# A change to a kernel

A Trainium2 kernel in raw Bass. Each change is traced through the code before it is run; then its result is given, and at the end why.

## The inputs

From the reference program:

~~~python
kernel_name = 'mk_decoder_preln_d2_seqx_r8_11ed19'
~~~

The reference program's inputs, by name, type and shape:

~~~text
x: float32 [8, 256, 128]
ctx_1024: float32 [8, 256, 128]
L0_attn_Wp: float32 [128, 384]
L0_attn_bp: float32 [384]
L0_attn_Wu: float32 [128, 128]
L0_attn_bu: float32 [128]
L0_attn_Wo: float32 [128, 128]
L0_attn_bo: float32 [128]
L0_xattn_igate_kernel: float32 [384, 4]
L0_xattn_igate_bias: float32 [4]
L0_xattn_fgate_kernel: float32 [384, 4]
L0_xattn_fgate_bias: float32 [4]
L0_xattn_rms_scale: float32 [32]
L0_ffn_waff: float32 [8, 128]
L0_ffn_W1: float32 [8, 128, 512]
L0_ffn_b1: float32 [8, 512]
L0_ffn_W2: float32 [8, 512, 128]
L0_ffn_b2: float32 [8, 128]
L0_ffn_affinity_threshold: float32 []
L1_attn_Wg: float32 [128, 128]
L1_attn_bg: float32 [128]
L1_attn_Wv: float32 [128, 128]
L1_attn_bv: float32 [128]
L1_attn_Wd: float32 [128, 128]
L1_attn_bd: float32 [128]
L1_xattn_wq: float32 [128, 128]
L1_xattn_wk: float32 [128, 128]
L1_xattn_wv: float32 [128, 128]
L1_xattn_wo: float32 [128, 128]
L1_ffn_w12: float32 [8, 512, 128]
L1_ffn_w3: float32 [8, 128, 256]
L1_ffn_gate_w: float32 [8, 128]
~~~

## The kernel

This version passes the check below. Parts that the changes do not touch are left out, as marked.

~~~python
import itertools
from contextlib import ExitStack
import numpy as np
import concourse.bass as bass
from concourse import mybir
F32 = mybir.dt.float32
BF16 = mybir.dt.bfloat16
I32 = mybir.dt.int32
ALU = mybir.AluOpType
ACT = mybir.ActivationFunctionType
AX = mybir.AxisListType
B, S, D = 8, 256, 128
P = 128
T = B * S // P
C = 4
CT = T // C
CW = CT * P
BC = CW // S
NH = 4
HD = D // NH
R = B * NH
E = 8
FK = 4
GH = 2
NA = 16
AD = 8
NP = B * NA
# ... lines 28 to 31 left out
OG = P // OW
SETS = -(-NP // 3)
# ... lines 34 to 39 left out
C_SLOTS = T + E - 1
C_GROUPS = -(-C_SLOTS // CT)
# ... lines 42 to 54 stand in the diff
                        ("gq", 8), ("gk", 8), ("gv", 8), ("gbias", 1), ("thr", 1), ("rms", HD), ("bo", D),
                        ("waffT", E), ("gateT", E), ("b2", D), ("prio", E), ("one_row", 1), ("half", 2)):
        COLS[name] = (at, width)
        at += width
    return at
# ... lines 60 to 67 stand in the diff
        def sb(name, shape, dt=F32):
            return es.enter_context(nc.sbuf_tensor(name, shape, dt))
# ... lines 70 to 76 stand in the diff
        ctxT = sb("ctxT", [P, T * P])
        ones = sb("ones", [P, P])
# ... lines 79 to 95 left out
        offset = sb("offset", [P, T])
        power = sb("power", [P, 2])
        scan_room = sb("scan_room", [P, 5, 2 * CW])
        gate, tnh, decay, drive, state = (scan_room[:, i, :].rearrange("p (n c) -> p n c", n=2) for i in range(5))
        zpad = sb("zpad", [P, 2, 68 * B])
        gkv = sb("gkv", [P, 8])
        sel_room = sb("sel_room", [P, R * P])
# ... lines 103 to 126 left out
        w_room = sb("w_room", [P, 2 * E * FK * P])
        w1 = w_room[:, 0:E * FK * P].rearrange("p (e f) -> p e f", e=E)
        w2 = w_room[:, E * FK * P:].rearrange("p (e k d) -> p e k d", e=E, k=FK)
        h_room = sb("h_room", [P, 2 * FK * CW])
# ... lines 131 to 142 left out
        rden = sb("rden", [P, T, E])
        aff = sb("aff", [P, T, E])
        amax = sb("amax", [P, T])
        eq = sb("eq", [P, T, E])
        pri = sb("pri", [P, T, E])
        pm = sb("pm", [P, T])
        oh = sb("oh", [P, T, E])
# ... lines 150 to 159 left out
        disp = sb("disp", [P, T, E])
        ndisp = sb("ndisp", [P, T, E])
        sums = scan_room[:, 4, :]
        size = sb("size", [P, E])
        tiles_of = sb("tiles_of", [P, E])
        tile_end = sb("tile_end", [P, E])
        shift = sb("shift", [P, E])
        row_of = sb("row_of", [P, T])
        position = sb("position", [P, E])
        gap = sb("gap", [P, E])
        to_row = sb("to_row", [P, T], I32)
        from_row = sb("from_row", [P, T], I32)
        passed = sums[:, 4 * E * T:4 * E * T + MAX_SLOTS * E].rearrange("p (n e) -> p n e", e=E)
        expert_f = sb("expert_f", [P, MAX_SLOTS])
# ... lines 174 to 179 stand in the diff
        G0 = scan_room[:, 2, :].rearrange("p (e d) -> p e d", d=D)
        b1_now = scan_room[:, 1, 0:2 * FK].rearrange("p (n k) -> p n k", n=2)
# ... lines 182 to 190 left out
        OT = sb("OT", [P, 2, 2 * P])
# ... lines 192 to 204 stand in the diff
        f_p = sb("f_p", [P, T])
        KT = w_room[:].rearrange("p (m s) -> p m s", s=S)
        QT = [room.rearrange("p (m s) -> p m s", s=S) for room in (h_room[:], sel_room[:])]
# ... lines 208 to 214 stand in the diff
            return psum[:, first * 512:(first + n) * 512].rearrange("p (r c) -> p r c", c=512)
        v_d = nc.dram_tensor("v_rows", (B, 2, P, D), F32, kind="Internal").ap()
# ... lines 217 to 224 stand in the diff
            a, w = COLS[name]
            return small[:, a:a + w]
        def cst(name):
            a, w = CONST[name]
            return const[:, a:a + w]
        ident = cst("ident")
# ... lines 231 to 300 left out
        c_totals = sem("c_totals")
# ... lines 302 to 308 stand in the diff
        c_h = sem("c_h")
# ... lines 310 to 316 stand in the diff
        d_xn = sem("d_xn")
# ... lines 318 to 330 left out
        e_turn = sem("e_turn")
# ... lines 332 to 334 left out
        e_j = sem("e_j")
# ... lines 336 to 338 left out
        e_read = sem("e_read")
# ... lines 340 to 345 left out
        f_zero = sem("f_zero")
        f_top = sem("f_top")
        f_d = sem("f_d")
# ... lines 349 to 355 stand in the diff
        f_mul = sem("f_mul")
        f_y = sem("f_y")
        f_yc = sem("f_yc")
# ... lines 359 to 392 left out
        def batch_at(step, offset):
            for b in range(B):
                if step == last_set(NA // OG * (b + 1) - 1) + offset:
                    return b
            return None
# ... lines 398 to 414 stand in the diff
                    return h, step - behind - start
            return None
        def turn_at(step):
            for h, start in enumerate(SLOT_START):
                g, left = divmod(step - start + 3, CT)
                if step == start - 1:
                    return h, 0
                if left == 0 and 0 < g < F_GROUPS[h]:
                    return h, g
            return None
        def group_tiles(h, g):
            return g * CT, min((g + 1) * CT, F_SLOTS[h])
        ACT_LOADS = (1, 3, 5, 7)
        def region_tile(tile):
# ... lines 429 to 452 stand in the diff
        by_dve = ("t", "group", "y", "gate", "route")
        def fill_bank(f):
            return ps[6 + f % 2]
        def read_count(f):
            mine = fills[f][0] in by_dve
            return sum((kind in by_dve) == mine for kind, _ in fills[:f + 1])
        def wait_read(eng, f):
            eng.wait_ge(e_read if fills[f][0] in by_dve else e_turned, read_count(f))
        block = es.enter_context(nc.Block())
        @block.sync
        def _(sp):
# ... lines 464 to 474 left out
            sp.dma_start(sel_room[0:3 * R, 0:R * P // 2], sel_in).then_inc(s_sel, 16)
# ... lines 476 to 479 left out
            sp.dma_start(w2, w2_in).then_inc(s_w2, 16)
# ... lines 481 to 494 stand in the diff
                if n not in ACT_LOADS:
                    tile = sp.value_load(tile_of[0:1, n:n + 1], min_val=0, max_val=E * T - 1)
                    sp.dma_start(xg[:, n, :], region_tile(tile)).then_inc(slot_load[n // CT], 16)
# ... lines 498 to 500 left out
            for g in range(C_GROUPS):
                t0, t1 = group_rows(g)
                sp.wait_ge(c_yc, t1)
                sp.dma_start(y_d[t0 * P:t1 * P].rearrange("(t p) d -> p t d", p=P),
                             yg[:, g % C, 0:(t1 - t0) * P].rearrange("p (t d) -> p t d", d=D)).then_inc(slot_stored[g], 16)
            sp.wait_ge(d_add, C)
            sp.dma_start(w12, w12_in).then_inc(s_w12, 16)
# ... lines 508 to 522 stand in the diff
# ... lines 523 to 525 left out
# ... lines 526 to 539 stand in the diff
                sp.dma_start(rows[:, c * CT:(c + 1) * CT, :], X[:, c * CT:(c + 1) * CT, :]).then_inc(s_out, 16)
            sp.wait_ge(s_out, 16 * C)
        @block.gpsimd
        def _(pool):
            pool.memset(ones[:], 1.0)
# ... lines 545 to 551 stand in the diff
            pool.memset(vaug[:, :, :, HD:HD + 1], 1.0).then_inc(pool_const, 1)
            ln_count = [0]
            def rstd_of(c):
                ln_count[0] += 1
                pool.wait_ge(var_ready, ln_count[0])
                t0, t1 = c * CT, (c + 1) * CT
                pool.tensor_tensor(rstd[:, t0:t1], vareps[:, t0:t1], power[:, 0:1].to_broadcast([P, CT]), ALU.pow).then_inc(rstd_ready, 1)
# ... lines 559 to 616 left out
            def fetch_tokens(c, which):
                for t in which:
                    t += c * CT
                    pool.indirect_dma_start(out=XN[:, t, :], out_offset=None, in_=y_d,
                                            in_offset=bass.IndirectOffsetOnAxis(ap=from_row[:, t:t + 1], axis=0)).then_inc(token_back[c], 16)
            fetch_tokens(0, range(CT))
            for c in range(C):
# ... lines 624 to 629 left out
                if c + 1 < C:
# ... lines 631 to 636 stand in the diff
# ... lines 637 to 641 left out
# ... lines 642 to 664 stand in the diff
            ln_count = [0]
            def copy_xnt(layer):
                def one(c):
                    n = ln_count[0]
                    act.wait_ge(xnt_turned, n + 1)
                    act.activation(XNT[layer % 2][:, c * CW:(c + 1) * CW], ps[n % 2][:], ACT.Copy).then_inc(xnt_ready, 1)
# ... lines 671 to 831 left out
            for step in range(LAST):
# ... lines 833 to 859 left out
                if turn is not None:
                    f = fill_of["slots", turn]
                    n = FIRST_GROUP[turn[0]] + turn[1]
                    t0, t1 = group_tiles(*turn)
                    w = (t1 - t0) * P
                    act.wait_ge(e_turn, f + 1)
                    if n == 0:
                        act.wait_ge(e_j, SETS)
                    if n >= 2:
# ... lines 869 to 879 stand in the diff
                    act.wait_ge(f_h, n + 1)
                    if n >= 2:
# ... lines 882 to 887 stand in the diff
# ... lines 888 to 1056 left out
                pe.matmul(in_tile, cst("earlier"), chosen, start=True, stop=True)
# ... lines 1058 to 1246 left out
            def next_fill(kind, which):
                f = fill_of[kind, which]
                if f >= 2:
                    wait_read(pe, f - 2)
                return f
            for step in range(LAST):
# ... lines 1253 to 1303 left out
                if c is not None:
# ... lines 1305 to 1308 left out
                    last.then_inc(e_turn, 1)
                c = chunk_at(step, AT_GATE)
                if c is not None:
                    f = next_fill("gate", c)
                    wait_read(pe, fill_of["norm", c])
                    for i in range(CT):
# ... lines 1315 to 1337 stand in the diff
                slot = slots_at(step)
                if slot is not None:
                    h, m = slot
                    n = FIRST_SLOT[h] + m
                    wait_read(pe, fill_of["slots", (h, m // CT)])
                    pe.wait_ge(f_w, n + 1)
                    if n == 0:
                        pe.wait_ge(e_max, SETS)
# ... lines 1346 to 1351 left out
                slot = slots_at(step, 1)
# ... lines 1353 to 1368 stand in the diff
        def _(dve):
            chain = [0]
            ln_count = [0]
            def link(ins):
                chain[0] += 1
                ins.then_inc(dve_seq, 1)
                dve.wait_ge(dve_seq, chain[0])
# ... lines 1376 to 1481 left out
            dve.tensor_copy(position[:], cst("region"))
# ... lines 1483 to 1501 left out
            def first_max(dst, scores, best, tiles=slice(0, T)):
                n = tiles.stop - tiles.start
                link(dve.tensor_tensor(eq[:, tiles], scores[:, tiles], best[:, tiles].unsqueeze(2).to_broadcast([P, n, E]), ALU.is_equal))
                link(dve.tensor_tensor(pri[:, tiles], eq[:, tiles], col("prio").unsqueeze(1).to_broadcast([P, n, E]), ALU.mult))
                link(dve.tensor_reduce(pm[:, tiles], pri[:, tiles], AX.X, ALU.max))
                return dve.tensor_tensor(dst[:, tiles], pri[:, tiles], pm[:, tiles].unsqueeze(2).to_broadcast([P, n, E]), ALU.is_equal)
            def chunk_tiles(c):
                return slice(c * CT, (c + 1) * CT)
# ... lines 1510 to 1525 left out
            def places_room():
                total, running, over, place = (sums[:, k * E * T:k * E * T + E * CT] for k in range(4))
                total, running, over = (a.rearrange("p (e t) -> p e t", e=E) for a in (total, running, over))
                return total, running, over, place.rearrange("p (t e) -> p t e", e=E)
# ... lines 1530 to 1598 left out
# ... lines 1599 to 1621 stand in the diff
                link(dve.tensor_reduce(expert_f[:, 0:n], passed[:, 0:n], AX.X, ALU.add))
                link(dve.tensor_scalar(expert_f[:, 0:n], expert_f[:, 0:n], float(E - 1), None, ALU.min))
                return dve.tensor_copy(dst, expert_f[:, 0:n])
            over = sums[:, 2 * E * T:3 * E * T].rearrange("p (e t) -> p e t", e=E)
            link(dve.tensor_tensor(size[:], position[:], cst("region"), ALU.subtract))
            link(dve.tensor_tensor(over, size[:].unsqueeze(2).to_broadcast([P, E, T]),
                                   cst("tile_sizes").unsqueeze(1).to_broadcast([P, E, T]), ALU.is_gt))
# ... lines 1629 to 1635 left out
            link(dve.tensor_tensor(expert_f[:, 0:C_SLOTS], expert_f[:, 0:C_SLOTS], cst("slot")[:, 0:C_SLOTS], ALU.add))
# ... lines 1637 to 1647 left out
                dve.scalar_tensor_tensor(out=cj[:, 0, lo], in0=row[:, lo], scalar=own, in1=cst("before")[:, m:m + S][:, lo],
                                         op0=ALU.is_ge, op1=ALU.mult, accum_out=cnt[:, 0, t:t + 1])
                dve.scalar_tensor_tensor(out=cj[:, 1, hi], in0=row[:, hi], scalar=own, in1=cst("after")[:, m:m + S][:, hi],
                                         op0=ALU.is_gt, op1=ALU.mult, accum_out=cnt[:, 1, t:t + 1]).then_inc(c_cnt, 1)
# ... lines 1652 to 1677 left out
            link(dve.scalar_tensor_tensor(out=shift[:], in0=shift[:], scalar=float(P), in1=cst("region"), op0=ALU.mult, op1=ALU.subtract))
# ... lines 1679 to 1760 left out
# ... lines 1761 to 1799 stand in the diff
                    dve.wait_ge(e_i, SETS)
                if n >= 2:
                    dve.wait_ge(f_h, n - 1)
                dve.tensor_copy(w12_now[:, n % 2, :], w12[:, bass.ds(e, 1), :].rearrange("p a f -> p (a f)")).then_inc(f_w, 1)
            def best_of(u):
                n0, n = 3 * u, len(problems_of(u))
                at = n0 % (RING * OG)
                return n, first_max_of[:].rearrange("p (x w) -> p x w", w=OW)[:, at:at + n, :]
            for step in range(LAST):
# ... lines 1809 to 1858 left out
                if c is not None:
# ... lines 1860 to 1872 stand in the diff
                            f_weights(SLOT_START.index(start), m)
                slot = slots_at(step)
                if slot is not None:
# ... lines 1876 to 1878 left out
                    if n >= 2:
                        dve.wait_ge(f_y, n - 1)
                    dve.tensor_tensor(f_hS[:, n % 2, GH:, :], ps[n % 2][:, GH * P:].rearrange("p (k c) -> p k c", k=GH),
# ... lines 1882 to 1902 stand in the diff
def _constants():
    c = np.zeros((P, NCONST), np.float32)
    i = np.arange(P)
    c[:, 0:P] = np.eye(P, dtype=np.float32)
# ... lines 1907 to 1913 stand in the diff
    for h in range(2):
        before = (s[None, :] < (h * P + i)[:, None]).astype(np.float32)
# ... lines 1916 to 1941 left out
        put(name, np.concatenate([gi[n], gf[n]], axis=1))
# ... lines 1943 to 1952 left out
    rows = np.arange(3 * R)[:, None, None] % R
# ... lines 1954 to 1982 left out
~~~

## The check

Each version is built for the chip and then run in the instruction-level simulator with its race detector on. The run must end, and the outputs must be finite and agree with the reference within bounds. A version can fail by a data race, a semaphore race, a deadlock, NaN or inf, wrong values, a read of memory that it has not written, or a refusal by the build. The simulator fills memory that was never written with NaN and refuses most reads of bytes that still belong to an earlier tile.

## Change 1, to the kernel above

~~~diff
--- before.py
+++ after.py
@@ -42,13 +42,16 @@
 REGION = T * P
 RANKS_FIRST, RANKS_BETWEEN = 5, 3
 TOP = 2
-PARTS = (range(0, T - 2 * CT), range(T - 2 * CT, T - CT), range(T - CT, T))
 SLOT_DELAY = 2
-F_SLOTS = [TOP * len(part) + E - 1 for part in PARTS]
+FULL = [max(0, TOP * CT * (c + 1) - (E - 1)) for c in range(1, C - 1)]
+F_SLOTS = [FULL[0], FULL[1] - FULL[0], TOP * T + E - 1 - FULL[1]]
+PHASES = len(F_SLOTS)
 F_GROUPS = [-(-n // CT) for n in F_SLOTS]
-FIRST_SLOT = [sum(F_SLOTS[:p]) for p in range(len(PARTS) + 1)]
-FIRST_GROUP = [sum(F_GROUPS[:p]) for p in range(len(PARTS) + 1)]
+FIRST_SLOT = [sum(F_SLOTS[:p]) for p in range(PHASES + 1)]
+FIRST_GROUP = [sum(F_GROUPS[:p]) for p in range(PHASES + 1)]
 MAX_SLOTS = max([C_SLOTS] + F_SLOTS)
+SLOTS_2 = sum(F_SLOTS)
+CARRY = D + 2
 def _pack_columns():
     at = 0
     for name, width in (("bw", 1), ("bk", 1), ("bu", 1), ("bg", 1), ("bv", 1), ("bd", 1), ("b1", E * FK),
@@ -60,8 +63,9 @@
 NCOLS = _pack_columns()
 CONST = {"ident": (0, P), "neg_ji": (P, P), "neg_ij": (2 * P, P), "before": (3 * P, 2 * S), "after": (3 * P + 2 * S, 2 * S),
          "earlier": (3 * P + 4 * S, P), "tile_sizes": (4 * P + 4 * S, T),
-         "slot": (4 * P + 4 * S + T, MAX_SLOTS), "region": (4 * P + 4 * S + T + MAX_SLOTS, E)}
-NCONST = CONST["region"][0] + E
+         "slot": (4 * P + 4 * S + T, MAX_SLOTS), "region": (4 * P + 4 * S + T + MAX_SLOTS, E),
+         "token": (4 * P + 4 * S + T + MAX_SLOTS + E, T), "spare": (4 * P + 4 * S + 2 * T + MAX_SLOTS + E, SLOTS_2)}
+NCONST = CONST["spare"][0] + SLOTS_2
 def build(nc, x, ctx_in, ctxT_in, small_in, const_in, wp_in, wu_in, wo_in, w1_in, w2_in, lw_in, aw_in, sel_in, w12_in, w3_in, out):
     es = ExitStack()
     with es:
@@ -70,7 +74,8 @@
         def sem(name):
             return es.enter_context(nc.semaphore(name))
         X = sb("X", [P, T, D])
-        XN = sb("XN", [P, T, D])
+        XN_room = sb("XN", [P, T, CARRY])
+        XN = XN_room[:, :, 0:D]
         XNT = [sb(f"XNT{i}", [P, T * P]) for i in range(2)]
         small = sb("small", [P, NCOLS])
         const = sb("const", [P, NCONST])
@@ -174,6 +179,11 @@
         expert_of = sb("expert_of", [P, C_SLOTS], I32)
         tile_of = sb("tile_of", [P, C_SLOTS], I32)
         f_expert_of = sb("f_expert_of", [P, FIRST_SLOT[-1]], I32)
+        f_tile_of = sb("f_tile_of", [P, SLOTS_2], I32)
+        f_prio = sb("f_prio", [P, SLOTS_2])
+        f_dest_f = sb("f_dest_f", [P, CT])
+        f_dest_row = sb("f_dest_row", [P, SLOTS_2], I32)
+        done = sb("done", [P, E])
         f_row = sb("f_row", [P, T])
         f_rows = sb("f_rows", [P, TOP, T], I32)
         w1_now = scan_room[:, 0, :].rearrange("p (n f) -> p n f", n=2)
@@ -192,13 +202,13 @@
         w12 = scan_room[:, 0:4, :].rearrange("p a (n c) -> p (a n) c", n=2)
         w3 = ctxT[:].rearrange("p (e k d) -> p e k d", e=E, k=GH)
         f_p2 = sb("f_p2", [P, T])
-        f_xg = [XNT[1][:].rearrange("p (t d) -> p t d", d=P), h_room[:, T * P:].rearrange("p (t d) -> p t d", d=P),
-                w_room[:, 0:2 * T * P].rearrange("p (t d) -> p t d", d=P)]
+        f_xg = [room.rearrange("p (t d) -> p t d", d=CARRY)
+                for room in (XNT[1][:, 0:F_SLOTS[0] * CARRY], h_room[:, T * P:T * P + F_SLOTS[1] * CARRY], w_room[:, 0:F_SLOTS[2] * CARRY])]
         f_hS = h_room[:, 8 * P:8 * P + 4 * GH * P].rearrange("p (n k c) -> p n k c", n=2, k=2 * GH)
         f_xgT = sel_room[:, 0:2 * CW].rearrange("p (n c) -> p n c", n=2)
         w12_now = sel_room[:, 2 * CW:4 * CW].rearrange("p (n f) -> p n f", n=2)
-        f_yg = sel_room[:, 4 * CW:8 * CW].rearrange("p (n c) -> p n c", n=4)
-        f_back_rows = w_room[:, E * FK * P:].rearrange("p (j t d) -> p j t d", j=TOP, d=P)
+        f_yg = sel_room[:, 4 * CW:8 * CW].rearrange("p (n d) -> p n d", d=D)
+        f_back_rows = w_room[:, E * FK * P:].rearrange("p (t j d) -> p t j d", j=TOP, d=D)
         f_m2 = sb("f_m2", [P, T])
         f_z = sb("f_z", [P, T])
         f_e = sb("f_e", [P, T])
@@ -208,7 +218,6 @@
         QM = sb("QM", [P, AHEAD, S])
         Va = v_room[:, 0:2 * NP * (AD + 1)].rearrange("p (n d) -> p n d", d=AD + 1)
         OV = sb("OV", [P, 2, S])
-        zero_row = OV[:, 0, 0:P]
         psum = es.enter_context(nc.psum_tensor("bank", [P, 8 * 512], F32))
         ps = [psum[:, i * 512:(i + 1) * 512] for i in range(8)]
         def banks(first, n):
@@ -217,8 +226,8 @@
         o_d = nc.dram_tensor("o_rows", (T, P, D), F32, kind="Internal").ap()
         xg_d = nc.dram_tensor("slot_rows", (E * REGION, D), F32, kind="Internal").ap()
         y_d = nc.dram_tensor("slot_outputs", (C_SLOTS * P, D), F32, kind="Internal").ap()
-        f_xg_d = [nc.dram_tensor(f"part_rows{h}", (F_SLOTS[h] * P, D), F32, kind="Internal").ap() for h in range(len(PARTS))]
-        f_y_d = [nc.dram_tensor(f"part_outputs{h}", (F_SLOTS[h] * P, D), F32, kind="Internal").ap() for h in range(len(PARTS))]
+        f_xg_d = nc.dram_tensor("expert_rows", (E * REGION, CARRY), F32, kind="Internal").ap()
+        f_y_d = nc.dram_tensor("token_outputs", (SLOTS_2 * P + TOP * T * P, D), F32, kind="Internal").ap()
         def problems(rows):
             return rows.rearrange("i p (g d) -> (i p g) d", d=AD).rearrange("(n p) d -> p n d", p=P)
         def col(name):
@@ -302,7 +311,7 @@
         c_rows = sem("c_rows")
         c_expert = sem("c_expert")
         c_sent = sem("c_sent")
-        slot_load = [sem(f"slot_load{g}") for g in range(max([C_GROUPS] + F_GROUPS))]
+        slot_load = [sem(f"slot_load{g}") for g in range(C_GROUPS)]
         c_xt = sem("c_xt")
         c_xtc = sem("c_xtc")
         c_w = sem("c_w")
@@ -310,7 +319,7 @@
         c_act = sem("c_act")
         c_y = sem("c_y")
         c_yc = sem("c_yc")
-        slot_stored = [sem(f"slot_stored{g}") for g in range(max([C_GROUPS] + F_GROUPS))]
+        slot_stored = [sem(f"slot_stored{g}") for g in range(C_GROUPS)]
         token_back = [sem(f"token_back{c}") for c in range(C)]
         c_acc = sem("c_acc")
         d_proj = sem("d_proj")
@@ -349,7 +358,11 @@
         f_ex = sem("f_ex")
         f_sorted = sem("f_sorted")
         f_expert = sem("f_expert")
-        f_sent = [sem(f"f_sent{h}") for h in range(len(PARTS))]
+        f_sent = [sem(f"f_sent{c}") for c in range(C)]
+        f_load = slot_load + [sem(f"f_load{n}") for n in range(C_GROUPS, FIRST_GROUP[-1])]
+        f_dest = sem("f_dest")
+        f_out = sem("f_out")
+        f_back = slot_stored
         f_w = sem("f_w")
         f_h = sem("f_h")
         f_silu = sem("f_silu")
@@ -398,17 +411,14 @@
         AT_T, AT_J, AT_PV, AT_GROUP = 2, 5, 6, 7
         AT_OUT, AT_Y = 13, 14
         AT_STATS, AT_NORM, AT_XT, AT_GATE = AT_Y + 1, AT_Y + 2, AT_Y + 3, AT_Y + 4
-        AT_TOP, AT_PLACE, AT_SEND = AT_Y + 5, AT_Y + 6, AT_Y + 7
-        SLOT_START = [SETS + AT_PV + SLOT_DELAY + FIRST_SLOT[h] + h for h in range(len(PARTS))]
-        LAST = SLOT_START[-1] + F_SLOTS[-1] + 1
+        AT_TOP, AT_PLACE, AT_SEND, AT_TABLE = AT_Y + 5, AT_Y + 6, AT_Y + 7, AT_Y + 7
+        OUT_BEHIND = 6
+        SLOT_START = [SETS + AT_PV + SLOT_DELAY + FIRST_SLOT[h] + h for h in range(PHASES)]
+        LATE_CHUNK = 2
+        LAST = SLOT_START[-1] + F_SLOTS[-1] + OUT_BEHIND
         def chunk_at(step, offset):
             b = batch_at(step, offset)
             return b // BC if b is not None and b % BC == BC - 1 else None
-        def part_at(step, offset):
-            for h, part in enumerate(PARTS):
-                if batch_at(step, offset) == part.stop * P // S - 1:
-                    return h
-            return None
         def slots_at(step, behind=0):
             for h, start in enumerate(SLOT_START):
                 if 0 <= step - behind - start < F_SLOTS[h]:
@@ -429,24 +439,26 @@
             return xg_d.rearrange("(t p) d -> p t d", p=P)[:, bass.ds(tile, 1), :].rearrange("p t d -> p (t d)")
         def c_group_size(g):
             return min(CT, C_SLOTS - g * CT)
-        def loads_of(h, g):
-            return 1 + sum(g < n for n in F_GROUPS[:h]) + (c_group_size(g) if g < C_GROUPS else 0)
-        def stores_of(h, g):
-            return 1 + sum(g < n for n in F_GROUPS[:h]) + (g < C_GROUPS)
         def part_and_group(n):
-            h = max(h for h in range(len(PARTS)) if FIRST_GROUP[h] <= n)
+            h = max(h for h in range(PHASES) if FIRST_GROUP[h] <= n)
             return h, n - FIRST_GROUP[h]
         def slot_rows_of(h, g):
             t0, t1 = group_tiles(h, g)
-            if h > 0:
-                t0, t1 = t0 + FIRST_SLOT[h] - F_SLOTS[0], t1 + FIRST_SLOT[h] - F_SLOTS[0]
-                return f_xg[2][:, t0:t1, :]
-            return f_xg[0][:, t0:t1, :] if t0 < T else f_xg[1][:, t0 - T:t1 - T, :]
+            return f_xg[h][:, t0:t1, :]
+        def loads_of(h, g):
+            n = FIRST_GROUP[h] + g
+            t0, t1 = group_tiles(h, g)
+            return (c_group_size(n) if n < C_GROUPS else 0) + t1 - t0
+        def expert_tile(tile):
+            return f_xg_d.rearrange("(t p) d -> p t d", p=P)[:, bass.ds(tile, 1), :].rearrange("p t d -> p (t d)")
+        def outputs_of(c):
+            first = SLOTS_2 * P + TOP * c * CT * P
+            return f_y_d[first:first + TOP * CT * P].rearrange("(t p j) d -> p t j d", p=P, j=TOP)
         fills = []
         for step in range(LAST):
             for kind, which in (("t", slot_at(step, AT_T)), ("pv", slot_at(step, AT_PV)), ("group", slot_at(step, AT_GROUP)),
                                 ("out", batch_at(step, AT_OUT)), ("y", batch_at(step, AT_Y)), ("norm", chunk_at(step, AT_XT)),
-                                ("gate", chunk_at(step, AT_GATE)), ("route", part_at(step, AT_PLACE)), ("slots", turn_at(step))):
+                                ("gate", chunk_at(step, AT_GATE)), ("route", chunk_at(step, AT_PLACE)), ("slots", turn_at(step))):
                 if which is not None:
                     fills.append((kind, which))
         fill_of = {f: n for n, f in enumerate(fills)}
@@ -481,14 +493,14 @@
             sp.wait_ge(pool_const, 1)
             sp.dma_start(xg_d.rearrange("(p k m) d -> p k (m d)", p=P, m=AHEAD * S // D),
                          QM[:].rearrange("p a s -> p (a s)").unsqueeze(1).to_broadcast([P, E * REGION * D // (P * AHEAD * S), AHEAD * S])).then_inc(c_zero, 16)
-            for h in range(len(PARTS)):
-                sp.dma_start(f_xg_d[h].rearrange("(t p) d -> p t d", p=P), zero_row.unsqueeze(1).to_broadcast([P, F_SLOTS[h], P])).then_inc(f_zero, 16)
             sp.dma_start(lw[:], lw_in).then_inc(s_lw, 16)
             def group_rows(g):
                 return g * CT, min((g + 1) * CT, C_SLOTS)
             for b in range(B):
                 sp.wait_ge(e_kvc, b + 1)
                 sp.dma_start(v_d[b].rearrange("i p d -> p i d"), v_tm[:, b]).then_inc(e_kvd, 16)
+            sp.dma_start(f_xg_d.rearrange("(p k m) d -> p k (m d)", p=P, m=4),
+                         QM[:].rearrange("p a s -> p (a s)")[:, 0:4 * CARRY].unsqueeze(1).to_broadcast([P, E * REGION // (4 * P), 4 * CARRY])).then_inc(f_zero, 16)
             sp.wait_ge(c_sent, 16 * T)
             sp.wait_ge(c_expert, 1)
             for n in range(C_SLOTS):
@@ -508,15 +520,14 @@
             sp.wait_ge(e_kt, 4 * C)
             sp.dma_start(w3, w3_in).then_inc(s_w3, 16)
             def load_slots(h):
-                sp.wait_ge(f_sent[h], 16 * TOP * len(PARTS[h]))
-                if h == 0:
-                    sp.wait_ge(e_j, SETS // 2 + 1)
-                else:
-                    sp.wait_ge(e_j, SETS)
-                    sp.wait_ge(e_turn, fill_of["slots", (h - 1, F_GROUPS[h - 1] - 1)] + 1)
-                for g in range(F_GROUPS[h]):
-                    t0, t1 = group_tiles(h, g)
-                    sp.dma_start(slot_rows_of(h, g), f_xg_d[h][t0 * P:t1 * P].rearrange("(t p) d -> p t d", p=P)).then_inc(slot_load[g], 16)
+                for c in range(C)[(0 if h == 0 else h + 1):h + 2]:
+                    sp.wait_ge(f_sent[c], 16 * TOP * CT)
+                sp.wait_ge(f_expert, h + 1)
+                sp.wait_ge(e_j, SETS // 2 + 1 if h < 2 else SETS)
+                for m in range(F_SLOTS[h]):
+                    n = FIRST_SLOT[h] + m
+                    tile = sp.value_load(f_tile_of[0:1, n:n + 1], min_val=0, max_val=E * T - 1)
+                    sp.dma_start(f_xg[h][:, m, :], expert_tile(tile)).then_inc(f_load[FIRST_GROUP[h] + m // CT], 16)
             for b in range(B):
                 if b == B - 1:
                     load_slots(0)
@@ -526,14 +537,11 @@
                 if b >= 2:
                     sp.wait_ge(e_turn, fill_of["out", b - 2] + 1)
                 sp.dma_start(Otm[:, b % 2], o_d[2 * b:2 * b + 2].rearrange("i p d -> p i d")).then_inc(e_ot[b % 2], 16)
-            for n in range(FIRST_GROUP[-1]):
-                if n + 2 in FIRST_GROUP[1:-1]:
-                    load_slots(FIRST_GROUP.index(n + 2))
-                h, g = part_and_group(n)
-                t0, t1 = group_tiles(h, g)
-                sp.wait_ge(f_yc, n + 1)
-                sp.dma_start(f_y_d[h][t0 * P:t1 * P].rearrange("(t p) d -> p t d", p=P),
-                             f_yg[:, n % 4, 0:(t1 - t0) * P].rearrange("p (t d) -> p t d", d=D)).then_inc(slot_stored[g], 16)
+            for h in range(1, PHASES):
+                load_slots(h)
+            sp.wait_ge(f_out, 16 * SLOTS_2)
+            for c in range(0, C, 2):
+                sp.dma_start(f_back_rows[:, c * CT:(c + 1) * CT], outputs_of(c)).then_inc(f_back[c], 16)
             rows = out.rearrange("(t p) d -> p t d", p=P)
             for c in range(C):
                 sp.wait_ge(f_acc, c + 1)
@@ -545,7 +553,6 @@
             pool.memset(power[:, 0:1], -0.5)
             pool.memset(power[:, 1:2], 0.5).then_inc(pool_seq, 1)
             pool.memset(zpad[:], 0.0)
-            pool.memset(zero_row, 0.0)
             pool.memset(QM[:], 0.0)
             pool.memset(first_max_of[:], 0.0)
             pool.memset(v_room[:, T * NH * (HD + 1):T * NH * (HD + 1) + HW], 0.0)
@@ -631,6 +638,15 @@
                     fetch_tokens(c + 1, range(CT - 1, CT))
             for c in range(C):
                 rstd_of(c)
+            def send_twice(c, i):
+                t = c * CT + i
+                if c == 0 and i == 0:
+                    pool.wait_ge(f_zero, 16)
+                if i == 0:
+                    pool.wait_ge(f_sorted, c + 1)
+                for j in range(TOP):
+                    pool.indirect_dma_start(out=f_xg_d, out_offset=bass.IndirectOffsetOnAxis(ap=f_rows[:, j, t:t + 1], axis=0),
+                                            in_=XN_room[:, t, :], in_offset=None).then_inc(f_sent[c], 16)
             for step in range(LAST):
                 v = set_at(step, AT_J)
                 if v is not None:
@@ -642,23 +658,22 @@
                 c = chunk_at(step, AT_STATS)
                 if c is not None:
                     rstd_of(c)
-                for i in range(T):
-                    h = part_at(step, AT_SEND + i)
-                    if h is not None and i < len(PARTS[h]):
-                        if i == 0:
-                            pool.wait_ge(f_zero, 16 * len(PARTS))
-                            pool.wait_ge(f_sorted, h + 1)
-                        t = PARTS[h].start + i
-                        for j in range(TOP):
-                            pool.indirect_dma_start(out=f_xg_d[h], out_offset=bass.IndirectOffsetOnAxis(ap=f_rows[:, j, t:t + 1], axis=0),
-                                                    in_=XN[:, t, :], in_offset=None).then_inc(f_sent[h], 16)
-            for h, part in enumerate(PARTS):
-                for g in range(F_GROUPS[h]):
-                    pool.wait_ge(slot_stored[g], 16 * stores_of(h, g))
-                for t in part:
-                    for j in range(TOP):
-                        pool.indirect_dma_start(out=f_back_rows[:, j, t, :], out_offset=None, in_=f_y_d[h],
-                                                in_offset=bass.IndirectOffsetOnAxis(ap=f_rows[:, j, t:t + 1], axis=0)).then_inc(token_back[t // CT], 16)
+                for i in range(CT):
+                    c = chunk_at(step, AT_SEND + i)
+                    if c is not None and c < LATE_CHUNK:
+                        send_twice(c, i)
+                c = chunk_at(step, AT_SEND)
+                if c is not None and c >= LATE_CHUNK:
+                    for i in range(CT):
+                        send_twice(c, i)
+                slot = slots_at(step, OUT_BEHIND)
+                if slot is not None:
+                    h, m = slot
+                    n = FIRST_SLOT[h] + m
+                    pool.wait_ge(f_dest, FIRST_GROUP[h] + m // CT + 1)
+                    pool.wait_ge(f_yc, n + 1)
+                    pool.indirect_dma_start(out=f_y_d, out_offset=bass.IndirectOffsetOnAxis(ap=f_dest_row[:, n:n + 1], axis=0),
+                                            in_=f_yg[:, n % T, :], in_offset=None).then_inc(f_out, 16)
         @block.scalar
         def _(act):
             act.dma_start(small[:], small_in).then_inc(s_small, 16)
@@ -869,11 +884,6 @@
                         h, g = part_and_group(n - 2)
                         act.wait_ge(f_h, FIRST_SLOT[h] + group_tiles(h, g)[1])
                     act.activation(f_xgT[:, n % 2, 0:w], fill_bank(f)[:, 0:w], ACT.Copy).then_inc(e_turned, 1)
-                h = part_at(step, AT_TOP)
-                if h is not None:
-                    part = slice(PARTS[h].start, PARTS[h].stop)
-                    act.wait_ge(f_d, h + 1)
-                    act.activation(f_e[:, part], f_z[:, part], ACT.Exp).then_inc(f_ex, 1)
                 slot = slots_at(step)
                 if slot is not None:
                     n = FIRST_SLOT[slot[0]] + slot[1]
@@ -882,6 +892,18 @@
                         act.wait_ge(f_mul, n - 1)
                     act.activation(f_hS[:, n % 2, 0:GH, :], ps[n % 2][:, 0:GH * P].rearrange("p (k c) -> p k c", k=GH),
                                    ACT.Silu).then_inc(f_silu, 1)
+                slot = slots_at(step, 1)
+                if slot is not None:
+                    n = FIRST_SLOT[slot[0]] + slot[1]
+                    act.wait_ge(f_y, n + 1)
+                    if n >= T:
+                        act.wait_ge(f_out, 16 * (n - T + 1))
+                    act.activation(f_yg[:, n % T, :], ps[3 + n % 2][:, 0:D], ACT.Copy).then_inc(f_yc, 1)
+            act.wait_ge(f_d, C)
+            act.activation(f_e[:], f_z[:], ACT.Exp).then_inc(f_ex, 1)
+            act.wait_ge(f_out, 16 * SLOTS_2)
+            for c in range(1, C, 2):
+                act.dma_start(f_back_rows[:, c * CT:(c + 1) * CT], outputs_of(c)).then_inc(f_back[c], 16)
         @block.tensor
         def _(pe):
             ln_count = [0]
@@ -1315,23 +1337,22 @@
                         t = c * CT + i
                         last = pe.matmul(fill_bank(f)[:, i * E:(i + 1) * E], XNT[0][:, t * P:(t + 1) * P], col("gateT"), start=True, stop=True)
                     last.then_inc(e_turn, 1)
-                h = part_at(step, AT_PLACE)
-                if h is not None:
-                    f = next_fill("route", h)
-                    pe.wait_ge(f_top, h + 1)
-                    width = len(PARTS[h]) * E
-                    sent = disp[:, PARTS[h].start:PARTS[h].stop, :].rearrange("p t e -> p (t e)")
-                    pe.matmul(fill_bank(f)[:, 0:width], cst("earlier"), sent, start=True, stop=True)
-                    pe.matmul(fill_bank(f)[:, width:2 * width], ones[:], sent, start=True, stop=True).then_inc(e_turn, 1)
+                c = chunk_at(step, AT_PLACE)
+                if c is not None:
+                    f = next_fill("route", c)
+                    pe.wait_ge(f_top, c + 1)
+                    sent = disp[:, c * CT:(c + 1) * CT, :].rearrange("p t e -> p (t e)")
+                    pe.matmul(fill_bank(f)[:, 0:CT * E], cst("earlier"), sent, start=True, stop=True)
+                    pe.matmul(fill_bank(f)[:, CT * E:2 * CT * E], ones[:], sent, start=True, stop=True).then_inc(e_turn, 1)
                 turn = turn_at(step)
                 if turn is not None:
                     f = next_fill("slots", turn)
                     h, g = turn
-                    pe.wait_ge(slot_load[g], 16 * loads_of(h, g))
+                    pe.wait_ge(f_load[FIRST_GROUP[h] + g], 16 * loads_of(h, g))
                     rows = slot_rows_of(h, g)
                     t0, t1 = group_tiles(h, g)
                     for i in range(t1 - t0):
-                        last = pe.transpose(fill_bank(f)[:, i * P:(i + 1) * P], rows[:, i, :], ident)
+                        last = pe.transpose(fill_bank(f)[:, i * P:(i + 1) * P], rows[:, i, 0:D], ident)
                     last.then_inc(e_turn, 1)
                 if u is not None and u >= 2:
                     first_pass(u)
@@ -1353,16 +1374,15 @@
                 if slot is not None:
                     h, m = slot
                     n = FIRST_SLOT[h] + m
-                    group = FIRST_GROUP[h] + m // CT
                     e = pe.value_load(f_expert_of[0:1, n:n + 1], min_val=0, max_val=E - 1)
                     pe.wait_ge(f_mul, n + 1)
                     if n == 0:
                         pe.wait_ge(s_w3, 16)
                         pe.wait_ge(e_p, SETS)
-                    if m % CT == 0 and group >= 2:
-                        pe.wait_ge(f_yc, group - 1)
+                    if n >= 2:
+                        pe.wait_ge(f_yc, n - 1)
                     for k in range(GH):
-                        last = pe.matmul(ps[3 + group % 2][:, (m % CT) * P:(m % CT + 1) * P], f_hS[:, n % 2, GH + k, :], w3[:, bass.ds(e, 1), k, :],
+                        last = pe.matmul(ps[3 + n % 2][:, 0:D], f_hS[:, n % 2, GH + k, :], w3[:, bass.ds(e, 1), k, :],
                                          start=(k == 0), stop=(k == GH - 1))
                     last.then_inc(f_y, 1)
         @block.vector
@@ -1599,23 +1619,6 @@
             choose(C - 1)
             running_places(C - 1)
             region_rows(C - 1)
-            def slot_places(n, in_tile, in_all):
-                total, running, over, place = (sums[:, k * E * T:k * E * T + E * n] for k in range(4))
-                total, running, over = (a.rearrange("p (e t) -> p e t", e=E) for a in (total, running, over))
-                place = place.rearrange("p (t e) -> p t e", e=E)
-                link(dve.tensor_copy(total, in_all.rearrange("p (t e) -> p e t", e=E)))
-                link(dve.tensor_tensor_scan(running.rearrange("p e t -> p (e t)"), ones[:, 0:E * n], total.rearrange("p e t -> p (e t)"),
-                                            0.0, ALU.mult, ALU.add))
-                link(dve.tensor_tensor(running, running, total, ALU.subtract))
-                link(dve.tensor_reduce(size[:], total, AX.X, ALU.add))
-                link(dve.tensor_tensor(over, size[:].unsqueeze(2).to_broadcast([P, E, n]),
-                                       cst("tile_sizes")[:, 0:n].unsqueeze(1).to_broadcast([P, E, n]), ALU.is_gt))
-                link(dve.tensor_reduce(tiles_of[:], over, AX.X, ALU.add))
-                link(dve.tensor_tensor_scan(tile_end[:], ones[:, 0:E], tiles_of[:], 0.0, ALU.mult, ALU.add))
-                link(dve.tensor_tensor(shift[:], tile_end[:], tiles_of[:], ALU.subtract))
-                link(dve.scalar_tensor_tensor(out=shift[:], in0=shift[:], scalar=float(P), in1=running[:, :, 0], op0=ALU.mult, op1=ALU.subtract))
-                link(dve.tensor_tensor(place, in_tile.rearrange("p (t e) -> p t e", e=E), running.rearrange("p e t -> p t e"), ALU.add))
-                return place, dve.tensor_tensor(place, place, shift[:].unsqueeze(1).to_broadcast([P, n, E]), ALU.add)
             def slot_experts(n, dst):
                 link(dve.tensor_tensor(passed[:, 0:n], tile_end[:].unsqueeze(1).to_broadcast([P, n, E]),
                                        cst("slot")[:, 0:n].unsqueeze(2).to_broadcast([P, n, E]), ALU.is_le))
@@ -1761,39 +1764,85 @@
             d_norm(4, 2)
             d_norm(4, 3)
             ln_count[0] = 5 * C
-            def best_two(h):
-                part = slice(PARTS[h].start, PARTS[h].stop)
-                link(dve.tensor_reduce(amax[:, part], aff[:, part], AX.X, ALU.max))
-                link(first_max(oh, aff, amax, part))
-                link(dve.scalar_tensor_tensor(out=rden[:, part], in0=oh[:, part], scalar=-3.0e38, in1=aff[:, part], op0=ALU.mult, op1=ALU.add))
-                link(dve.tensor_reduce(f_m2[:, part], rden[:, part], AX.X, ALU.max))
-                dve.tensor_tensor(f_z[:, part], f_m2[:, part], amax[:, part], ALU.subtract).then_inc(f_d, 1)
-                link(first_max(ndisp, rden, f_m2, part))
-                dve.tensor_tensor(disp[:, part], oh[:, part], ndisp[:, part], ALU.add).then_inc(f_top, 1)
-            def route(h):
-                part = slice(PARTS[h].start, PARTS[h].stop)
-                width = len(PARTS[h]) * E
-                f = fill_of["route", h]
+            def best_two(c):
+                ts = chunk_tiles(c)
+                link(dve.tensor_reduce(amax[:, ts], aff[:, ts], AX.X, ALU.max))
+                link(first_max(oh, aff, amax, ts))
+                link(dve.tensor_copy(XN_room[:, ts, D + 1], pm[:, ts]))
+                link(dve.scalar_tensor_tensor(out=rden[:, ts], in0=oh[:, ts], scalar=-3.0e38, in1=aff[:, ts], op0=ALU.mult, op1=ALU.add))
+                link(dve.tensor_reduce(f_m2[:, ts], rden[:, ts], AX.X, ALU.max))
+                dve.tensor_tensor(f_z[:, ts], f_m2[:, ts], amax[:, ts], ALU.subtract).then_inc(f_d, 1)
+                link(first_max(ndisp, rden, f_m2, ts))
+                dve.tensor_tensor(disp[:, ts], oh[:, ts], ndisp[:, ts], ALU.add).then_inc(f_top, 1)
+            def route(c):
+                ts = chunk_tiles(c)
+                f = fill_of["route", c]
+                total, running, over, place = places_room()
+                in_tile, in_all = (fill_bank(f)[:, k * CT * E:(k + 1) * CT * E].rearrange("p (t e) -> p t e", e=E) for k in range(2))
                 dve.wait_ge(e_turn, f + 1)
-                place, last = slot_places(len(PARTS[h]), fill_bank(f)[:, 0:width], fill_bank(f)[:, width:2 * width])
-                last.then_inc(e_read, 1)
+                dve.tensor_copy(place, in_tile)
+                dve.tensor_copy(total, in_all.rearrange("p t e -> p e t")).then_inc(e_read, 1)
                 dve.wait_ge(e_read, read_count(f))
+                link(dve.tensor_tensor_scan(running.rearrange("p e t -> p (e t)"), ones[:, 0:E * CT], total.rearrange("p e t -> p (e t)"),
+                                            0.0, ALU.mult, ALU.add))
+                link(dve.tensor_tensor(running, running, total, ALU.subtract))
+                link(dve.tensor_tensor(shift[:], position[:], running[:, :, 0], ALU.subtract))
+                link(dve.tensor_reduce(size[:], total, AX.X, ALU.add))
+                link(dve.tensor_tensor(place, place, running.rearrange("p e t -> p t e"), ALU.add))
+                link(dve.tensor_tensor(place, place, shift[:].unsqueeze(1).to_broadcast([P, CT, E]), ALU.add))
                 for j, pick in enumerate((oh, ndisp)):
-                    link(dve.tensor_tensor(eq[:, part], place, pick[:, part], ALU.mult))
-                    link(dve.tensor_reduce(f_row[:, part], eq[:, part], AX.X, ALU.add))
-                    last = dve.tensor_copy(f_rows[:, j, part], f_row[:, part])
+                    link(dve.tensor_tensor(eq[:, ts], place, pick[:, ts], ALU.mult))
+                    link(dve.tensor_reduce(f_row[:, ts], eq[:, ts], AX.X, ALU.add))
+                    last = dve.tensor_copy(f_rows[:, j, ts], f_row[:, ts])
                     if j == 0:
                         link(last)
                 last.then_inc(f_sorted, 1)
-                slot_experts(F_SLOTS[h], f_expert_of[:, FIRST_SLOT[h]:FIRST_SLOT[h + 1]]).then_inc(f_expert, 1)
-                dve.wait_ge(f_ex, h + 1)
-                link(dve.tensor_scalar(f_p[:, part], f_e[:, part], 1.0, None, ALU.add))
-                link(dve.reciprocal(f_m2[:, part], f_p[:, part]))
-                link(dve.tensor_tensor(f_p2[:, part], f_e[:, part], f_m2[:, part], ALU.mult))
+                link(dve.tensor_tensor(position[:], position[:], size[:], ALU.add))
+            def slot_list(h):
+                n, mine = F_SLOTS[h], slice(FIRST_SLOT[h], FIRST_SLOT[h + 1])
+                over = sums[:, 2 * E * T:3 * E * T].rearrange("p (e t) -> p e t", e=E)
+                full_only = float(P - 1) if h < PHASES - 1 else 0.0
+                link(dve.scalar_tensor_tensor(out=size[:], in0=position[:], scalar=-full_only, in1=cst("region"), op0=ALU.add, op1=ALU.subtract))
+                link(dve.tensor_tensor(over, size[:].unsqueeze(2).to_broadcast([P, E, T]),
+                                       cst("tile_sizes").unsqueeze(1).to_broadcast([P, E, T]), ALU.is_gt))
+                link(dve.tensor_reduce(tiles_of[:], over, AX.X, ALU.add))
+                dve.tensor_scalar(gap[:], tiles_of[:], -1.0, float(T), ALU.mult, ALU.add)
+                link(dve.tensor_tensor(shift[:], tiles_of[:], done[:], ALU.subtract))
+                link(dve.tensor_tensor_scan(tile_end[:], ones[:, 0:E], shift[:], 0.0, ALU.mult, ALU.add))
+                link(slot_experts(n, f_expert_of[:, mine]))
+                link(dve.tensor_scalar(f_prio[:, mine], expert_f[:, 0:n], -1.0, float(E), ALU.mult, ALU.add))
+            def slot_tiles(h):
+                n, mine = F_SLOTS[h], slice(FIRST_SLOT[h], FIRST_SLOT[h + 1])
+                crossed = passed[:, 0:n, 0:E - 1]
+                link(dve.tensor_tensor(gap[:, 0:E - 1], gap[:, 0:E - 1], done[:, 1:E], ALU.add))
+                link(dve.tensor_tensor(crossed, crossed, gap[:, 0:E - 1].unsqueeze(1).to_broadcast([P, n, E - 1]), ALU.mult))
+                link(dve.tensor_reduce(expert_f[:, 0:n], crossed, AX.X, ALU.add))
+                link(dve.scalar_tensor_tensor(out=expert_f[:, 0:n], in0=expert_f[:, 0:n], scalar=done[:, 0:1], in1=cst("slot")[:, 0:n],
+                                              op0=ALU.add, op1=ALU.add))
+                link(dve.tensor_scalar(expert_f[:, 0:n], expert_f[:, 0:n], float(E * T - 1), None, ALU.min))
+                dve.tensor_copy(f_tile_of[:, mine], expert_f[:, 0:n]).then_inc(f_expert, 1)
+                dve.wait_ge(f_expert, h + 1)
+                if h < PHASES - 1:
+                    link(dve.tensor_tensor(size[:], tile_end[:], shift[:], ALU.subtract))
+                    link(dve.tensor_scalar(size[:], size[:], -1.0, float(n), ALU.mult, ALU.add))
+                    link(dve.scalar_tensor_tensor(out=size[:], in0=size[:], scalar=0.0, in1=shift[:], op0=ALU.max, op1=ALU.min))
+                    link(dve.tensor_tensor(done[:], done[:], size[:], ALU.add))
+            def destinations(h, g):
+                t0, t1 = group_tiles(h, g)
+                rows = slot_rows_of(h, g)
+                n0, n1 = FIRST_SLOT[h] + t0, FIRST_SLOT[h] + t1
+                dve.wait_ge(f_load[FIRST_GROUP[h] + g], 16 * loads_of(h, g))
+                dest = f_dest_f[:, 0:t1 - t0]
+                link(dve.tensor_tensor(dest, rows[:, :, D + 1], f_prio[:, n0:n1], ALU.is_equal))
+                link(dve.tensor_tensor(dest, rows[:, :, D], dest, ALU.subtract))
+                link(dve.tensor_tensor(dest, dest, cst("spare")[:, n0:n1], ALU.max))
+                dve.tensor_copy(f_dest_row[:, n0:n1], dest).then_inc(f_dest, 1)
+                dve.wait_ge(f_dest, FIRST_GROUP[h] + g + 1)
+            link(dve.tensor_copy(XN_room[:, :, D], cst("token")))
+            link(dve.tensor_copy(position[:], cst("region")))
+            link(dve.tensor_tensor(done[:], position[:], cst("region"), ALU.subtract))
             def f_weights(h, m):
                 n = FIRST_SLOT[h] + m
-                if m == 0:
-                    dve.wait_ge(f_expert, h + 1)
                 e = dve.value_load(f_expert_of[0:1, n:n + 1], min_val=0, max_val=E - 1)
                 if n == 0:
                     dve.wait_ge(s_w12, 16)
@@ -1860,13 +1909,19 @@
                     f = fill_of["gate", c]
                     dve.wait_ge(e_turn, f + 1)
                     dve.tensor_copy(aff[:, c * CT:(c + 1) * CT], fill_bank(f)[:, 0:CT * E].rearrange("p (t e) -> p t e", e=E)).then_inc(e_read, 1)
-                h = part_at(step, AT_TOP)
-                if h is not None:
-                    dve.wait_ge(e_read, read_count(fill_of["gate", PARTS[h].stop // CT - 1]))
-                    best_two(h)
-                h = part_at(step, AT_PLACE)
-                if h is not None:
-                    route(h)
+                c = chunk_at(step, AT_TOP)
+                if c is not None:
+                    dve.wait_ge(e_read, read_count(fill_of["gate", c]))
+                    best_two(c)
+                c = chunk_at(step, AT_PLACE)
+                if c is not None:
+                    route(c)
+                c = chunk_at(step, AT_TABLE)
+                if c is not None and c >= 1:
+                    slot_list(c - 1)
+                c = chunk_at(step, AT_TABLE + 1)
+                if c is not None and c >= 1:
+                    slot_tiles(c - 1)
                 for start in SLOT_START:
                     if step == start - 1:
                         for m in range(2):
@@ -1882,21 +1937,17 @@
                                       f_hS[:, n % 2, 0:GH, :], ALU.mult).then_inc(f_mul, 1)
                     if m + 2 < F_SLOTS[h]:
                         f_weights(h, m + 2)
-                slot = slots_at(step, 1)
-                if slot is not None and (slot[1] % CT == CT - 1 or slot[1] == F_SLOTS[slot[0]] - 1):
-                    h, m = slot
-                    group = FIRST_GROUP[h] + m // CT
-                    w = (m % CT + 1) * P
-                    dve.wait_ge(f_y, FIRST_SLOT[h] + m + 1)
-                    if group >= 4:
-                        h, g = part_and_group(group - 4)
-                        dve.wait_ge(slot_stored[g], 16 * stores_of(h, g))
-                    dve.tensor_copy(f_yg[:, group % 4, 0:w], ps[3 + group % 2][:, 0:w]).then_inc(f_yc, 1)
+                if slot is not None and slot[1] % CT == 0:
+                    destinations(slot[0], slot[1] // CT)
+            dve.wait_ge(f_ex, 1)
+            link(dve.tensor_scalar(f_p[:], f_e[:], 1.0, None, ALU.add))
+            link(dve.reciprocal(f_m2[:], f_p[:]))
+            link(dve.tensor_tensor(f_p2[:], f_e[:], f_m2[:], ALU.mult))
             for c in range(C):
-                dve.wait_ge(token_back[c], 16 * CT + 16 * TOP * CT)
+                dve.wait_ge(f_back[c], 16 * 2)
                 for j, weight in enumerate((f_m2, f_p2)):
                     for t in range(c * CT, (c + 1) * CT):
-                        last = dve.scalar_tensor_tensor(out=X[:, t, :], in0=f_back_rows[:, j, t, :], scalar=weight[:, t:t + 1],
+                        last = dve.scalar_tensor_tensor(out=X[:, t, :], in0=f_back_rows[:, t, j, :], scalar=weight[:, t:t + 1],
                                                         in1=X[:, t, :], op0=ALU.mult, op1=ALU.add)
                     last.then_inc((f_first, f_acc)[j], 1)
                     dve.wait_ge((f_first, f_acc)[j], c + 1)
@@ -1907,7 +1958,9 @@
     c[:, P:2 * P] = np.where(i[:, None] > i[None, :], NEG, 0.0)
     c[:, 2 * P:3 * P] = np.where(i[None, :] > i[:, None], NEG, 0.0)
     for name, values in (("earlier", i[:, None] < i[None, :]), ("tile_sizes", P * np.arange(T)[None, :]),
-                         ("slot", np.arange(MAX_SLOTS)[None, :]), ("region", REGION * np.arange(E)[None, :])):
+                         ("slot", np.arange(MAX_SLOTS)[None, :]), ("region", REGION * np.arange(E)[None, :]),
+                         ("token", SLOTS_2 * P + 1 + TOP * (P * np.arange(T)[None, :] + i[:, None])),
+                         ("spare", P * np.arange(SLOTS_2)[None, :] + i[:, None])):
         at, width = CONST[name]
         c[:, at:at + width] = values
     s = np.arange(S)
~~~

### Trace

1. Hunks in order.
- Constants: `PARTS` goes; `FULL`, `PHASES`, `SLOTS_2`, `CARRY` come; `F_SLOTS` is redefined; the `const` table gains `token` and `spare`.
- Buffers: `XN` becomes a 128-column view of the 130-column `XN_room`; new `f_tile_of`, `f_prio`, `f_dest_f`, `f_dest_row`, `done`; new layouts of `f_xg`, `f_yg` and `f_back_rows`; `zero_row` goes.
- DRAM: one `f_xg_d` by expert, one `f_y_d` by token and choice.
- Semaphores: four `f_sent`; `f_load` extends `slot_load`; `f_dest` and `f_out` are new; `f_back` is `slot_stored`.
- Schedule: slot starts, `OUT_BEHIND`, per-chunk routing.
- SP: the zero fill moves and reads `QM`; tile loads are dynamic; it fetches even result chunks.
- Pool: sends per chunk, one scatter per slot into `f_y_d`.
- ACT: copies `f_yg` from banks 3 and 4, one late Exp, fetches odd chunks.
- PE: routing per chunk, `ps[3 + n % 2]` per slot.
- DVE: `best_two`, `route`, `slot_list`, `slot_tiles`, `destinations`, final combination.

2. Constants. `T`=16, `CT`=4, `E`=8. `FULL`=[9, 17], so `F_SLOTS`=[9, 8, 22], `FIRST_SLOT`=[0, 9, 17, 39], `F_GROUPS`=[3, 2, 6] and `FIRST_GROUP`=[0, 3, 5, 11]. `C_SLOTS`=23 and `C_GROUPS`=6. After two chunks there are 16 tiles' worth of pairs, so at least 9 are full; after three, at least 17. The last phase needs at most 39-17=22. The capacities hold.

3. Regions. `f_xg[0]` takes 9*130=1170 of the 2048 columns of `XNT[1]`. `f_xg[1]` takes 2048 to 3088 of the 4096 in `h_room`, above `f_hS` at 1024 to 2048. `f_xg[2]` takes 2860 columns of `w_room`, below `f_back_rows` at 4096. `f_yg` is 16 rows of 128 in `sel_room` 2048 to 4096. `passed` ends at 512+184=696 of 1024. No overlap.

4. Tile arithmetic. In `slot_list`, `scalar=-full_only` with `is_gt` over 128k counts full tiles (127 subtracted), and with 0 counts all occupied ones. The slot tile is `done[0]` + slot + the sum over passed experts of (16 - tiles_of[e] + done[e+1]). That equals 16e + done[e] + (slot - sum of earlier `shift`), the right tile. `done` then grows by min(max(n - start, 0), shift), exactly what the phase took. `gap` is written without a link, but several linked DVE instructions on the strict FIFO queue follow before `slot_tiles` reads it.

5. Destinations. `SLOTS_2 * P`=4992. A token row carries 4993+2*token. When the carried priority equals the slot's, 1 is subtracted, giving j=0, otherwise j=1; `(t p j)` matches. A zero padding row has carry 0 and priority 0, and `max` with `spare` (at most 4991) sends it to its own spare row. This needs `col("prio")` to be E-e; its values are left out. Each real row is unique. The carry columns are written by `XN_room[:, :, D]` and `XN_room[:, ts, D + 1]` before `f_sorted`, on which Pool waits.

6. Does `XN` as a view break an omitted use? Printed uses such as `XN[:, t, :]` are legal with row step 130. Other uses are left out.

7. Step order. By the set count of 43, chunk 1 ends near set 21, chunk 2 near 31, chunk 3 near 42. Tables fall near steps 43, 53 and 64; slot starts are 51, 61 and 70. SP waits on `f_sent[0]`, `f_sent[1]` and `f_expert` 1 before `load_slots(0)`; these come from Pool and DVE steps below 46, which do not need the last `Otm`. Phase 1 waits for step 53 work and is used at 60; phase 2 waits for 64 and is used at 69. No cycle is seen.

8. Loads. `f_load` has 6+5=11 entries. Group 0 waits for 16*(4+4)=128, group 2 for 16*(4+1)=80, group 5 for 16*(3+4)=112, group 10 for 16*2=32. Each is the full total of that semaphore, so every DMA has landed. PE and DVE both wait on it. `f_back[c]` reaches 16 from phase C and 32 from the final fetch, matching `16 * 2`. `f_sent[c]` waits for 16*8=128, again a full total.

9. PSUM. PE writes `ps[3 + n % 2]` after `f_yc` n-1, which means slot n-2 was copied; ACT reads after `f_y` n+1. Banks alternate and are guarded.

10. Zero fill. SP now reads `QM` columns 0 to 520 after the loop on `e_kvc`. Are they still zero, and does anything hold back the writer of `QM`? The only printed wait on `f_zero` is in `send_twice`, at chunk 0's send. `QM` has `AHEAD` ring entries, but its later writers and the value of `AHEAD` are left out. The fill moves 16384*130*4 bytes, about 8.5 MB, so the read window is long. This stays an open risk of a data race that the printed lines cannot settle.

11. Reuse of `f_yg`. ACT writes `f_yg[:, n % T, :]`; for n >= 16 it first executes `act.wait_ge(f_out, 16 * (n - T + 1))`. Pool reads the row by the indirect DMA ending `.then_inc(f_out, 16)`. All 39 DMAs use this one semaphore.
Slot 16: ACT waits for 16, meant to prove that DMA 0 has read row 0. Pool's waits before a scatter are `f_dest` and `f_yc` n+1 only; it never waits for an earlier scatter. ACT has already raised `f_yc` to 16, so DMAs 0 to 15 can be issued. Pool's step for n=15 (h=1, m=6) is 61+6+6=73, while ACT's copy of slot 16 is at step 69, but those steps bind no engine to another; by the step numbers alone about eleven are out.

12. Does order on the Pool queue make 16 mean DMA 0? The Trainium skill, DMA: Bandwidth & Descriptors, states that a DMA runs over several SDMA engines which post +1 each independently, and that with two in flight on one semaphore a wait for 16*(k+1) can pass before DMA k has fully landed, since DMA k+1's early increments fill the count. By count alone, 15 increments of DMA 0 and one of DMA 1 meet a wait for 16. Engine order on one ring does not tie the 16 engines together.

13. The middle and the end. At n=27 the wait is 192 for DMA 11, with later ones possibly in flight. At n=38 it is 368 for DMA 22, while up to DMA 37 may have been issued. Both waits have the same fault. The totals `f_out, 16 * SLOTS_2`=624 on SP and ACT are sound. The consequence is that ACT may overwrite a row while a straggling engine still reads it. The removed code held one `slot_stored[g]` per group for this purpose.

14. Late combination. `f_d` reaches 4, ACT takes one Exp, DVE waits `f_ex` 1, then uses `f_m2` and `f_p2` for j=0 and j=1 against `f_back_rows[:, t, j, :]`. Weights and order agree.

15. Weighing. Routing arithmetic, regions and full-total waits hold. The firm finding is the partial wait on `f_out`, a form of wait that begins at slot 16. The `QM` read is a second, unprovable risk, and would show as a data race earlier. A simulator that takes Pool DMAs as completing in order could accept the `f_out` wait, which leaves some chance of a pass. The forecast is a semaphore race on `f_out`.

Verdict before the run: it fails with a semaphore race (chance of passing: 32 in 100).

### Result

The version failed with a semaphore race.

~~~text
SemaphoreRace: Activation (I-2724) waits for semaphore $247 f_out >= 112, which can be met by Pool (I-1532) (incremented it to 112) and also by Pool (I-1607) (incremented it to 352): on hardware the wait may pass after either.
~~~

## Trying a fix

Steps 11 to 13 found this fault. The message's 112 is 16*7, so ACT is at slot 22 waiting for scatter 6; 352 is 16*22, scatter 21, which nothing in Pool orders after scatter 6. The repair must order batches of scatters and count whole batches.

~~~diff
--- before.py
+++ after.py
@@ -673,4 +673,6 @@
                     pool.wait_ge(f_dest, FIRST_GROUP[h] + m // CT + 1)
                     pool.wait_ge(f_yc, n + 1)
+                    if n > 0 and n % CT == 0:
+                        pool.wait_ge(f_out, 16 * n)
                     pool.indirect_dma_start(out=f_y_d, out_offset=bass.IndirectOffsetOnAxis(ap=f_dest_row[:, n:n + 1], axis=0),
                                             in_=f_yg[:, n % T, :], in_offset=None).then_inc(f_out, 16)
@@ -897,6 +899,6 @@
                     n = FIRST_SLOT[slot[0]] + slot[1]
                     act.wait_ge(f_y, n + 1)
-                    if n >= T:
-                        act.wait_ge(f_out, 16 * (n - T + 1))
+                    if n >= T and n % CT == 0:
+                        act.wait_ge(f_out, 16 * (n - T + CT))
                     act.activation(f_yg[:, n % T, :], ps[3 + n % 2][:, 0:D], ACT.Copy).then_inc(f_yc, 1)
             act.wait_ge(f_d, C)
~~~

Slot 16 now waits for 64, slot 20 for 128, up to 384 at slot 36. Pool issues scatter 4k only after 64k, so later increments follow the counted ones. Each ACT wait covers four row reuses and needs only scatters of copies already made, so no cycle appears. No semaphore is added. The remaining doubt is a fault so far hidden, chiefly the unprinted writers of QM during the zero fill. Chance of passing: 79 in 100.

The patched version passed the check.

The pass confirms that the patch removes the race, in the simulator only, since the patched version was not run on a chip. It cures with more order than needed: Pool holds at most four scatters in flight, giving up overlap, and its waits at slots 28, 32 and 36 serve no ACT wait. "Each ACT wait covers four row reuses" is false at slot 36, which covers three. The `QM` doubt guessed at left-out lines. The "must" of the try is too strict: a reuse wait for the total of all scatters that could have been issued by then needs no order among them.

## Why change 1 failed

The rule is in the Trainium skill's DMA page: the engines finish independently, so two DMAs in flight on one semaphore make a partial count ambiguous. It is safe if each uncounted increment is ordered after the wait or after the counted ones. Before the change, the wait on the store four groups back ordered later stores on its `slot_stored[g]`. A chip could be harmed: ACT may overwrite a row that a lagging scatter still reads (not run).

The trace in hindsight. The forecast was right. Steps 11 and 12 decided it. A false phrase is in step 13: "The removed code held one `slot_stored[g]` per group". There g is the index inside a part and the parts share the semaphores: 14 groups on 6 of them, waited for with cumulative `stores_of` totals. Step 15's slot 16 is the first such wait in code order. The message names slot 22. The doubt of step 10 about `QM` and those of steps 5 and 6 rested on left-out lines. The patched version keeps those lines and passes, which settles them for the simulator only.

To carry over. When per-item DMAs that reuse a ring of buffers share one semaphore, check each reuse wait: it is safe if each DMA on that semaphore that it does not count is ordered after the wait or after the counted ones. Otherwise the smaller count alone does not identify the oldest DMA.
